# A change to a kernel

A Trainium2 kernel in raw Bass. Each change is traced through the code before it is run; then its result is given, and at the end why.

## The inputs

From the reference program:

~~~python
kernel_name = 'mk_macaron_d1_jaxref_r4_02c34a'
~~~

The reference program's inputs, by name, type and shape:

~~~text
L0_attn_x: float32 [8, 512, 256]
L0_attn_Wq: float32 [256, 256]
L0_attn_Wk: float32 [256, 256]
L0_attn_Wv: float32 [256, 256]
L0_attn_Wb: float32 [256, 4]
L0_attn_qc_w: float32 [256, 4]
L0_attn_kc_w: float32 [256, 4]
L0_attn_vc_w: float32 [256, 4]
L0_attn_fir_s: float32 [4, 64, 3]
L0_attn_fir_l: float32 [4, 64, 31]
L0_attn_gW1: float32 [1280, 128]
L0_attn_gb1: float32 [128]
L0_attn_gW2: float32 [128, 4]
L0_attn_gb2: float32 [4]
L0_attn_temp: float32 [4]
L0_attn_eps_floor: float32 [4, 4]
L0_attn_onorm_w: float32 [64]
L0_attn_Wo: float32 [256, 256]
L0_ffn_w1: float32 [256, 1024]
L0_ffn_b1: float32 [1024]
L0_ffn_w2: float32 [1024, 256]
L0_ffn_b2: float32 [256]
~~~

## The kernel

This version passes the check below. Parts that the changes do not touch are left out, as marked.

~~~python
from contextlib import ExitStack
import concourse.bass as bass
from concourse import mybir
F32 = mybir.dt.float32
F32R = mybir.dt.float32r
ALU = mybir.AluOpType
ACT = mybir.ActivationFunctionType
AX = mybir.AxisListType
SEQS, T, C = 8, 512, 256
P = 128
TILES = T // P
HALVES = C // P
HEADS, D = 4, 64
HID = 1024
KT = HID // P
CHUNK = 32
CPT = P // CHUNK
UNITS = TILES * HEADS
BR = 4
CONV = 4
GROUPS = C // 32
LONG, SHORT = 31, 3
TAPG = 8
PAD = 4 * (TAPG - 1)
WIDE = 32 + T
RING = 2
def macaron_kernel(nc, x, Wq, Wk, Wv, Wb, qc_w, kc_w, vc_w, fir_s, fir_l, gW1, gb1, gW2, gb2,
                   temp, eps_floor, onorm_w, Wo, w1, b1, w2, b2, out):
    ctx = ExitStack()
    with ctx:
        def sb(name, shape, dt=F32):
            return ctx.enter_context(nc.sbuf_tensor(name, shape, dt))
        def sem(name):
            return ctx.enter_context(nc.semaphore(name))
# ... lines 35 to 46 left out
        wh_hi, wh_lo = sb("wh_hi", [P, HALVES, P], F32R), sb("wh_lo", [P, HALVES, P], F32R)
        b1_col = sb("b1_col", [P, KT])
        b2_half = sb("b2_half", [P, C])
        wb_pad = sb("wb_pad", [P, HALVES, 32])
        conv_col = sb("conv_col", [P, 3, HALVES, CONV])
        fir_w = sb("fir_w", [P, GROUPS, TAPG + 1, 32])
# ... lines 53 to 55 left out
        gb1_col = sb("gb1_col", [P, 1])
# ... lines 57 to 60 left out
        arena = sb("arena", [P, 8, TILES * C])
# ... lines 62 to 71 left out
        dv_tok = flat[:, 1024:3072].rearrange("p (u s d) -> p u s d", u=UNITS, s=2)
        f_tok = flat[:, 3072:5120].rearrange("p (u s d) -> p u s d", u=UNITS, s=2)
        sq = arena[:, 5, :].rearrange("p (n t) -> p n t", n=2)
# ... lines 75 to 78 left out
        x_in = sb("x_in", [P, TILES, C])
        x1_tok = sb("x1_tok", [P, TILES, C])
        x2_tok = sb("x2_tok", [P, TILES, C])
        xt_hi, xt_lo = sb("xt_hi", [P, HALVES, T], F32R), sb("xt_lo", [P, HALVES, T], F32R)
# ... lines 83 to 89 left out
        qk_fm = sb("qk_fm", [P, HALVES, 2, T])
        v_fm = sb("v_fm", [P, HALVES, T])[:, :, :]
        v_shift = sb("v_shift", [P, GROUPS, WIDE])
        dv_fm = [v_shift[:, h, 32:WIDE] for h in range(HEADS)]
        c1v = v_shift[:, 0:2, 32:WIDE].rearrange("p g (u d) -> p g u d", d=D)
# ... lines 95 to 98 left out
        t_low = v_shift[:, 6:8, 32:WIDE].rearrange("p g (u j) -> p g u j", j=D)
        f_fm = sb("f_fm", [P, HEADS, T])
        rows_fm = sb("rows_fm", [96, T])
        rows_tok = sb("rows_tok", [P, 3, UNITS])
        nrm, inv = sb("nrm", [P, 2, UNITS]), sb("inv", [P, 2, UNITS])
        c1, c2n = sb("c1", [P, UNITS]), sb("c2n", [P, UNITS])
# ... lines 105 to 115 left out
        pre = f_fm
# ... lines 117 to 137 left out
        STATE = 7
        MERGE = [("y1", (5, 6)), ("x12", (0, 1)), ("t21", (7,)), ("y2", (5, 6)), ("xab", (0, 1))]
        RECUR = [("rec", (5, 6)), ("o", (0, 1) * TILES), ("state", (STATE,))]
        FFN_A = [("upa", (2, 3) + (2,) * (KT - 2)), ("outa", (3, 4))]
        STATS = [("dv_t", (3, 4, 0, 1)), ("gate", (7, 2, 5, 6))]
        LN2 = [("ln2", (4, 0))]
        V = [("v", (1, 3))]
        STAT = [("stat", (4,))]
# ... lines 146 to 165 stand in the diff
            def __init__(self, mode, i=None):
                self.mode = mode
                self.i = None if mode == "head" else i
                self.j = 0 if mode == "head" else None if mode == "tail" else i + 1
                self.front, self.back = mode != "tail", mode != "head"
# ... lines 171 to 188 left out
        def claim(pe, at, what, k=0):
            b, uses, _ = content(at, what, k)
            pe.wait_ge(emptied[b], uses)
            return BANKS[b], filled[b]
        def where(at, what, k=0):
            b, _, _ = content(at, what, k)
            return BANKS[b], filled[b]
        def arrive(eng, at, what, k=0):
            b, _, fills = content(at, what, k)
            eng.wait_ge(filled[b], fills)
            return BANKS[b], emptied[b]
        def copied(eng, at, what, k=0):
            b, uses, _ = content(at, what, k)
            eng.wait_ge(emptied[b], uses + 1)
# ... lines 203 to 209 left out
        bias1_added = sem("bias1_added")
        x2_begun = sem("x2_begun")
        bias2_added = sem("bias2_added")
# ... lines 213 to 224 left out
        silu_made = sem("silu_made")
        v_stored = sem("v_stored")
        v_shifted = sem("v_shifted")
        kq_squared = sem("kq_squared")
        rows_made = sem("rows_made")
        nrm_made = sem("nrm_made")
        qnrm_made = sem("qnrm_made")
        qroot_made = sem("qroot_made")
        kqroot_made = sem("kqroot_made")
        l_made = sem("l_made")
        l_stored, l_loaded = sem("l_stored"), sem("l_loaded")
        inverted = sem("inverted")
# ... lines 237 to 242 stand in the diff
        du_made = sem("du_made")
        s_ready = sem("s_ready")
        s_made = sem("s_made")
# ... lines 246 to 250 left out
        pre_made = sem("pre_made")
        hm_made = sem("hm_made")
# ... lines 253 to 277 left out
        def _(sp):
            sp.sem_inc(y_stored, 1)
            loads = 0
            def load(dst, src, **kw):
                nonlocal loads
                loads += 1
                sp.dma_start(dst, src, **kw).then_inc(c_loaded, 16)
            def load_x(n):
                src = x_v[n:n + 1] if isinstance(n, int) else x_v[bass.ds(n, 1)]
                sp.dma_start(x_in[:, :, :], src.rearrange("a p t c -> (a p) t c")).then_inc(x_loaded, 16)
# ... lines 288 to 294 left out
            sp.dma_start(wh_st, gW1[0:C, :].rearrange("(k p) n -> p k n", p=P)).then_inc(w_loaded, 16)
# ... lines 296 to 329 left out
            def one_pass(at):
                if at.front:
# ... lines 332 to 335 left out
                    sp.wait_ge(silu_made, 6 * j + 2)
                    sp.dma_start(v_dram.rearrange("h p t -> p h t"), v_fm).then_inc(v_stored, 16)
                    sp.wait_ge(v_stored, 16 * j + 16)
                    for s in range(CONV):
                        sp.dma_start(v_shift[32 * s:32 * s + 32, :, PAD + s:PAD + T],
                                     v_dram.rearrange("h (g c) t -> c (h g) t", c=32)[:, :, 0:T - s]).then_inc(v_shifted, 16)
# ... lines 342 to 355 left out
                    for c in range(CPT - 1):
                        col = CHUNK * (c % 2)
# ... lines 358 to 360 left out
                if at.back:
# ... lines 362 to 364 left out
                    sp.dma_start(dst.rearrange("a p t c -> (a p) t c"), x2_tok[:, :, :]).then_inc(y_stored, 16)
# ... lines 366 to 368 left out
        def _(pool):
# ... lines 370 to 400 left out
            for par in range(2):
                for st in range(2):
                    for slot in range(BR):
                        rows = stat_sel[:, BR * (2 * par + st) + slot, 32 * st:32 * st + BR * HEADS]
                        make(pool.memset(rows.rearrange("d (h s) -> d h s", s=BR)[:, :, slot:slot + 1], 1.0))
            for n in range(2):
                for slot in range(BR):
# ... lines 408 to 414 stand in the diff
                    pool.wait_ge(y_stored, 16 * at.i + 1)
                    pool.wait_ge(x1_made, 2 * at.i + 2)
                    pool.sem_inc(passed, 1)
                    pool.tensor_copy(x2_tok[:, :, :], x1_tok[:, :, :]).then_inc(x2_begun, 1)
                    pool.wait_ge(x2_begun, at.i + 1)
                if at.front:
# ... lines 421 to 427 stand in the diff
                    for k in range(1, CHUNK - 1):
                        below = CHUNK - 1 - k
                        shape = [CPT * UNITS, below, k]
                        prod = l_prod[:, 0:below * k].rearrange("p (i j) -> p i j", i=below)
                        pool.tensor_tensor(prod, l_inv[:, k + 1:, k:k + 1].broadcast_to(shape),
                                           l_inv[:, k:k + 1, 0:k].broadcast_to(shape), ALU.mult).then_inc(inverted, 1)
                        n += 1
                        pool.wait_ge(inverted, INV_STEPS * j + n)
                        pool.tensor_tensor(l_inv[:, k + 1:, 0:k], l_inv[:, k + 1:, 0:k], prod, ALU.add).then_inc(inverted, 1)
                        n += 1
                        pool.wait_ge(inverted, INV_STEPS * j + n)
                    diagonal = arena[0:CPT * UNITS, 6, 0:CHUNK * CHUNK:CHUNK + 1]
# ... lines 440 to 443 left out
                    pool.sem_inc(passed, 1)
                    pool.tensor_copy(l_turned[:, :, :], l_inv.rearrange("p i j -> p j i")).then_inc(inverted, 1)
                    n += 1
# ... lines 447 to 460 stand in the diff
        def _(act):
            act.wait_ge(ffn_loaded, 4 * 16)
            def root(n, seq):
                act.wait_ge(var_made[n], seq + 1)
                act.activation(std[n], std[n], ACT.Sqrt).then_inc(std_made[n], 1)
            def high(at, n, seq, what):
                for h in range(HALVES):
                    bank, _ = arrive(act, at, what, h)
                    act.activation(xt_hi[:, h, :], bank, ACT.Copy).then_inc(xhi_made[n], 1)
            def gelu(at, f, seq, m):
                bank, read = arrive(act, at, ("upa", "upc")[f], m)
                if m >= 2:
                    act.wait_ge(h_split[f], KT * seq + m - 1)
                act.activation(h_f[:, m % 2, :], bank, ACT.Gelu, bias=b1_col[:, m:m + 1]).then_inc(read, 1)
            def out_of(at, what, k, dst, func=ACT.Copy, src=None, **kw):
                bank, read = arrive(act, at, what, k)
                act.activation(dst, bank if src is None else src(bank), func, **kw).then_inc(read, 1)
            def stat_square(at, n):
# ... lines 479 to 483 left out
                src = (dv_tok if n % 2 else f_tok)[:, us, :, :].rearrange("p u s d -> p (u s d)")
                act.activation(sq[:, n % 2, :], src, ACT.Square).then_inc(stat_squared, 1)
            def one_pass(at):
                i, j = at.i, at.j
                def tap(m):
                    bank, _ = arrive(act, at, "vkq"[m // 2], m % 2)
                    if m >= 2:
                        act.wait_ge(silu_made, 6 * j + m - 1)
                    act.activation(conv_acc[:, m % 2, :], bank, ACT.Identity,
                                   scale=conv_col[:, KQV[m // 2], m % 2, CONV - 1:CONV]).then_inc(tap_made, 1)
                def silu(m):
# ... lines 495 to 500 stand in the diff
                def du_copy(t):
                    act.wait_ge(du_ready, TILES * i + t + 1)
                    act.activation(du[:, :, :, :], psum[:, 5:7, 0:HALVES * D].rearrange("p a (h d) -> p a h d", h=HALVES),
# ... lines 504 to 508 left out
                def pairs(bank):
                    return bank.rearrange("p (u j) -> p u j", j=CHUNK)
                if at.back:
# ... lines 512 to 516 left out
                    out_of(at, "t21", 0, t_low[32:64, :, :, 0:CHUNK],
                           src=lambda b: b[32:64, :].rearrange("p (g u j) -> p g u j", g=2, j=CHUNK))
# ... lines 519 to 560 left out
                if at.back:
                    bank, read = arrive(act, at, "stat")
                    act.activation(stat_fm[32:64, :], bank[32:64, :], ACT.Copy)
                    act.activation(stat_fm[0:32, :], bank[0:32, :], ACT.Sqrt, scale=1.0 / D).then_inc(read, 1)
                if at.front:
# ... lines 566 to 568 left out
                    silu(1)
                    tap(3)
                    silu(2)
                    silu(3)
                    act.wait_ge(silu_made, 6 * j + 4)
                    for h in range(HALVES):
                        act.activation(sq[:, h, :], qk_fm[:, h, 0, :], ACT.Square).then_inc(kq_squared, 1)
                    rows, read = arrive(act, at, "rows")
                    act.activation(rows_fm[0:32, :], rows[0:32, :], ACT.Copy)
                    act.activation(rows_fm[32:64, :], rows[32:64, :], ACT.Sigmoid).then_inc(read, 1)
# ... lines 579 to 590 stand in the diff
                        out_of(at, "k_t", t, arena[:, 0, 512 * t:512 * t + 512])
                    out_of(at, "hidden", 0, hid_fm[:, :])
                if at.back:
# ... lines 594 to 636 stand in the diff
                    act.wait_ge(setup_dve, SETUP_DVE)
            every_pass(act, one_pass)
        def product3(pe, dst, a_hi, a_lo, b_hi, b_lo, first, last, **kw):
            pe.matmul(dst, a_hi, b_hi, start=first, stop=False, **kw)
            pe.matmul(dst, a_hi, b_lo, start=False, stop=False, **kw)
            return pe.matmul(dst, a_lo, b_hi, start=False, stop=last, **kw)
        @block.tensor
        def _(pe):
            pe.wait_ge(const_made, IDENT_MADE)
            def gate_sums(at):
                pe.wait_ge(const_made, CONST_MADE)
                pe.wait_ge(c_loaded, C_LOADED * 16)
                bank, full = claim(pe, at, "sums", 0)
# ... lines 650 to 653 left out
                last.then_inc(full, 1)
                bank, full = claim(pe, at, "sums", 1)
                for par in range(2):
                    slots = (1, 0, 2, 3) if par else (0, 1, 2, 3)
# ... lines 658 to 660 left out
                last.then_inc(full, 1)
            def turn(at, what, k, src):
                bank, full = claim(pe, at, what, k)
                for n in range(4):
                    last = pe.transpose(bank[:, P * n:P * n + P], src(n), ident[:, :])
                last.then_inc(full, 1)
# ... lines 667 to 670 left out
            def to_tok(at, what, src):
                for t in range(2):
                    turn(at, what, t, lambda n: src(n % 2)[:, P * (2 * t + n // 2):P * (2 * t + n // 2) + P])
# ... lines 674 to 677 left out
            def ffn_step(at, f, seq, n):
                kind, m, k = STEPS[n]
                up, outs = ("upa", "outa") if f == 0 else ("upc", "outc")
                if kind == "up":
                    bank, full = claim(pe, at, up, m) if k == 0 else where(at, up, m)
# ... lines 683 to 690 left out
                    if k == HALVES - 1:
                        last.then_inc(full, 1)
                else:
                    if k == 0:
                        pe.wait_ge(h_split[f], KT * seq + m + 1)
                    bank, full = claim(pe, at, outs, k) if m == 0 else where(at, outs, k)
# ... lines 697 to 700 left out
                    if m == KT - 1:
                        last.then_inc(full, 1)
# ... lines 703 to 710 left out
            def merge(at):
# ... lines 712 to 714 left out
                banks = [claim(pe, at, "y1", q) for q in range(2)]
                pe.sem_inc(passed, 1)
                for u in range(UNITS):
                    for q in range(2):
# ... lines 719 to 721 left out
                        if u == UNITS - 1:
                            last.then_inc(banks[q][1], 1)
# ... lines 724 to 726 left out
                banks = [claim(pe, at, "x12", q) for q in range(2)]
                t_bank, t_full = claim(pe, at, "t21")
                pe.sem_inc(passed, 1)
                for u in range(UNITS):
                    for q in (1, 0):
# ... lines 732 to 734 left out
                        if u == UNITS - 1:
                            last.then_inc(banks[q][1], 1)
# ... lines 737 to 741 left out
                copied(pe, at, "x12", 1)
                banks = [claim(pe, at, "y2", b) for b in range(2)]
                pe.sem_inc(passed, 1)
                for u in range(UNITS):
                    last = pe.matmul(banks[u // 8][0][0:D, D * (u % 8):D * (u % 8) + D], l_half[:, u // 8, u % 8, :], x_t[D:P, u, D:P],
                                     start=True, stop=True)
                    if u % 8 == 7:
                        last.then_inc(banks[u // 8][1], 1)
# ... lines 750 to 756 stand in the diff
                        copied(pe, at, "y2", u // 8)
                        pe.sem_inc(passed, 1)
                    last = pe.matmul(banks[u // 8][0][0:D, D * (u % 8):D * (u % 8) + D], t_low[0:D, u // 8, u % 8, :],
                                     y_half[:, u // 8, D * (u % 8):D * (u % 8) + D], start=True, stop=True)
                    if u % 8 == 7:
                        last.then_inc(banks[u // 8][1], 1)
                fill(at, range(12, 14))
                copied(pe, at, "xab", 0)
                copied(pe, at, "xab", 1)
            def tile_step(at, t):
# ... lines 767 to 784 left out
                for h, p, half, part, cols in by_head:
                    src = rhs_tok[:, p, half, :] if t > 0 else c1v[:, 0, h, :]
# ... lines 787 to 807 left out
            def projection(at, what, m, which):
                bank, full = claim(pe, at, what, m)
                cols = slice(P * m, P * m + P)
                for k in range(HALVES):
                    last = product3(pe, bank, wqkv_hi[:, which, k, cols], wqkv_lo[:, which, k, cols], xt_hi[:, k, :],
                                    xt_lo[:, k, :], k == 0, k == HALVES - 1)
                last.then_inc(full, 1)
# ... lines 815 to 820 left out
            def gate_stats(at, h):
                bank, full = where(at, "gate", h)
                pe.matmul(bank, gate_st[:, h, :], stat_fm[0:64, :], start=False, stop=True).then_inc(full, 1)
            def k_rows(at):
                j = at.j
                bank, full = claim(pe, at, "rows")
                for k in range(HALVES):
                    for n, part in enumerate((xt_hi, xt_lo)):
                        pe.matmul(bank[32:64, :], wb_pad[:, k, :], part[:, k, :].bitcast(F32), start=(k + n == 0),
                                  stop=(k + n == 2))
                for h in range(HALVES):
                    pe.wait_ge(kq_squared, 4 * j + h + 1)
                    last = pe.matmul(bank[0:32, :], kq_sel[:, h, :], sq[:, h, :], start=(h == 0), stop=(h == 1),
                                     skip_group_check=True)
                last.then_inc(full, 1)
# ... lines 836 to 841 stand in the diff
                        for b in range(2):
                            rows = slice(D * b, D * b + D)
                            last = pe.matmul(grams[b][0][32 * c:32 * c + 32, 32 * u:32 * u + 32], qk_fm[rows, half, 0, cols],
                                             qk_fm[rows, half, 0, cols], start=True, stop=True)
                            if u == UNITS // 2 - 1 and c == CPT - 1:
                                last.then_inc(grams[b][1], 1)
                copied(pe, at, "rows")
                bank, full = claim(pe, at, "rows_t")
# ... lines 850 to 852 left out
                last.then_inc(full, 1)
            def q_rows(at):
                bank, full = claim(pe, at, "rows_q")
                for h in range(HALVES):
                    pe.wait_ge(kq_squared, 4 * at.j + 2 + h + 1)
                    last = pe.matmul(bank[64:96, :], kq_sel[:, h, :], sq[:, h, :], start=(h == 0), stop=(h == 1))
                last.then_inc(full, 1)
            def q_rows_turn(at):
                copied(pe, at, "rows_q")
                bank, full = claim(pe, at, "rows_qt")
                pe.sem_inc(passed, 1)
                for t in range(TILES):
                    last = pe.transpose(bank[:, 32 * t:32 * t + 32], rows_fm[64:96, P * t:P * t + P], ident[64:96, 64:96])
                last.then_inc(full, 1)
            def attend(at, r):
                banks = [claim(pe, at, "at", 2 * r + p) for p in range(2)]
                pe.sem_inc(passed, 1)
                for n in range(4):
                    t, half = 2 * r + n // 2, n % 2
                    toks = slice(P * t, P * t + P)
                    for p in range(2):
                        rows = slice(D * p, D * p + D)
                        last = pe.matmul(banks[p][0][:, P * n:P * n + P], qk_fm[rows, half, 0, toks], qk_fm[rows, half, 1, toks],
                                         start=True, stop=True)
                        if n == 3:
                            last.then_inc(banks[p][1], 1)
            def off_diagonal(at, what):
                banks = [claim(pe, at, what, p) for p in range(2)]
                pe.sem_inc(passed, 1)
                wide = what == "lhalf"
                for u in range(UNITS // 2):
                    t, half = u // HALVES, u % HALVES
                    for q in (1,) if wide else (0, 1):
                        later = slice(P * t + D * q, P * t + D * q + D)
                        sooner = slice(P * t, P * t + D) if wide else slice(P * t + D * q, P * t + D * q + 32)
                        width = D if wide else CHUNK
                        for p in range(2):
                            rows = slice(D * p, D * p + D)
                            last = pe.matmul(banks[p][0][D * q:D * q + D, width * u:width * u + width],
# ... lines 892 to 909 stand in the diff
                    merge(at)
                    for p in range(2):
                        claim(pe, at, "rec", p)
                    claim(pe, at, "state")
# ... lines 914 to 939 left out
                if at.back:
                    pe.wait_ge(max_made, i + 1)
                    bank, full = claim(pe, at, "stat")
                    for n, src in enumerate((ms_tok, mx_tok)):
                        src = src[:, :, :].rearrange("p u s -> p (u s)")
                        for t in range(TILES):
                            last = pe.matmul(bank[32 * n:32 * n + 32, P * t:P * t + P],
                                             src[:, BR * HEADS * t:BR * HEADS * t + 32], ident[:, :], start=True, stop=True)
                    last.then_inc(full, 1)
                if at.front:
                    projection(at, "v", 1, 2)
                    for m in range(2):
                        projection(at, "k", m, 0)
                if at.back:
                    pe.wait_ge(stat_made, i + 1)
                    for h in range(HEADS):
# ... lines 956 to 964 stand in the diff
                        pe.wait_ge(hm_made, HEADS * i + h + 1)
                        last = pe.matmul(bank[32 * h:32 * h + 32, :], w2g_pad[:, h % 2, :], pre[:, h, :],
# ... lines 967 to 993 stand in the diff
                    for b in range(2):
                        bank, full = claim(pe, at, "wo", b)
                        for t in (2 * b, 2 * b + 1):
                            for k in range(HALVES):
                                rows = slice(P * t, P * t + P)
                                last = product3(pe, bank[:, C * (t % 2):C * (t % 2) + C], xt_hi[:, k, rows], xt_lo[:, k, rows],
# ... lines 1000 to 1010 stand in the diff
                    for n in range(attend_at):
                        ffn_step(at, 1, i, n)
                if at.front:
                    attend(at, 1)
# ... lines 1015 to 1017 left out
                if at.front:
                    off_diagonal(at, "lpair")
# ... lines 1020 to 1033 left out
        def _(dve):
# ... lines 1035 to 1078 left out
            def one_pass(at):
# ... lines 1080 to 1087 left out
                def stats(k, src):
# ... lines 1089 to 1095 left out
                    dve.tensor_scalar(std[k], mv[k][:, :, 1], 1e-5, None, ALU.add).then_inc(var_made[k], 1)
# ... lines 1097 to 1115 left out
                def split(f, seq, m):
                    copied(dve, at, ("upa", "upc")[f], m)
                    if m >= RING:
                        dve.wait_ge(h_used[f], (KT - 1) * seq + m - RING + 1)
# ... lines 1120 to 1130 left out
                def conv(m):
                    bank, read = arrive(dve, at, "vkq"[m // 2], m % 2)
                    w = conv_col[:, KQV[m // 2], m % 2, :]
                    acc = conv_acc[:, m % 2, :]
                    dve.wait_ge(tap_made, 6 * j + m + 1)
                    for s in range(1, CONV):
                        link(dve.scalar_tensor_tensor(out=acc[:, s:], in0=bank[:, 0:T - s], scalar=w[:, CONV - 1 - s:CONV - s],
                                                      in1=acc[:, s:], op0=ALU.mult, op1=ALU.add))
                    dve.sem_inc(read, 1)
                    dve.sem_inc(conv_made, 1)
                def stat_sum(n):
                    us, slots = slice(HEADS * (n // 2), HEADS * (n // 2) + HEADS), slice(2 * (n % 2), 2 * (n % 2) + 2)
                    dve.wait_ge(stat_squared, 2 * TILES * i + n + 1)
                    return dve.tensor_reduce(ms_tok[:, us, slots], sq[:, n % 2, :].rearrange("p (u s d) -> p u s d", s=2, d=D),
                                             AX.X, ALU.add).then_inc(stat_used, 1)
# ... lines 1146 to 1177 left out
                if at.back:
# ... lines 1179 to 1181 left out
                    dve.tensor_copy(y_pair[64:96, :, :], bank[64:96, :].rearrange("p (u j) -> p u j", j=CHUNK)).then_inc(read, 1)
                    bank, read = arrive(dve, at, "x12", 1)
                    dve.tensor_copy(x_t[64:96, :, 96:128], bank[64:96, :].rearrange("p (u j) -> p u j", j=CHUNK)).then_inc(read, 1)
# ... lines 1185 to 1235 left out
                if at.front:
                    dve.wait_ge(bias1_added, j + 1)
# ... lines 1238 to 1260 left out
                def hidden(h):
                    bank, read = arrive(dve, at, "gate", h)
                    link(dve.tensor_tensor(pre[:, h, :], bank, hid_fm[:, :], ALU.add))
                    dve.sem_inc(read, 1)
                    dve.sem_inc(pre_made, 1)
                def attend(r):
                    for p in range(2):
                        bank, read = arrive(dve, at, "at", 2 * r + p)
                        dve.tensor_tensor(at_tok[:, 8 * r + p:8 * r + 8:2, :], bank.rearrange("p (n i) -> p n i", n=4),
                                          up_incl[:, :].unsqueeze(1).broadcast_to([P, 4, P]), ALU.mult).then_inc(read, 1)
                def k_rows():
                    bank, read = arrive(dve, at, "rows_t")
                    for r in range(2):
                        ins = dve.tensor_copy(rows_tok[:, r, :].rearrange("p (t h) -> p t h", t=TILES),
                                              bank[:, 0:TILES * 64].rearrange("p (t r h) -> p t r h", t=TILES, r=2)[:, :, r, 0:HEADS])
                    link(ins)
                    dve.sem_inc(read, 1)
                    dve.tensor_scalar(nrm[:, 0, :], rows_tok[:, 0, :], 1e-6, None, ALU.add).then_inc(nrm_made, 1)
                    dve.wait_ge(kqroot_made, j + 1)
                    link(dve.reciprocal(inv[:, 0, :], nrm[:, 0, :]))
                    link(dve.tensor_tensor(c1[:, :], rows_tok[:, 1, :], inv[:, 0, :], ALU.mult))
# ... lines 1282 to 1289 left out
                    dve.tensor_tensor(l_tok[:, :, :], l_tok[:, :, :],
                                      low_strict[:, :].unsqueeze(1).broadcast_to([P, UNITS, CHUNK]), ALU.mult).then_inc(l_made, 1)
                def q_rows():
                    bank, read = arrive(dve, at, "rows_qt")
                    link(dve.tensor_copy(rows_tok[:, 2, :].rearrange("p (t h) -> p t h", t=TILES),
                                         bank[:, 0:TILES * 32].rearrange("p (t h) -> p t h", t=TILES)[:, :, 0:HEADS]))
                    dve.sem_inc(read, 1)
                    dve.tensor_scalar(nrm[:, 1, :], rows_tok[:, 2, :], 1e-6, None, ALU.add).then_inc(qnrm_made, 1)
                def q_inverse():
                    dve.wait_ge(qroot_made, j + 1)
                    dve.reciprocal(inv[:, 1, :], nrm[:, 1, :])
                def off_diagonal(what):
                    for p in range(2):
                        bank, read = arrive(dve, at, what, p)
                        if what == "lhalf":
                            dve.tensor_tensor(l_half[:, :, p::2, :], bank[D:P, :].rearrange("p (g u j) -> p g u j", g=2, j=D),
                                              c2n[D:P, :].rearrange("p (g u) -> p g u", g=2)[:, :, p::2].unsqueeze(3)
                                              .broadcast_to([D, 2, UNITS // 4, D]), ALU.mult).then_inc(read, 1)
                        else:
                            dve.tensor_tensor(l_pair[:, p::2, :], bank[:, 0:UNITS // 2 * CHUNK].rearrange("p (u j) -> p u j", j=CHUNK),
                                              c2n[:, p::2].unsqueeze(2).broadcast_to([P, UNITS // 2, CHUNK]),
                                              ALU.mult).then_inc(read, 1)
                if at.front:
                    conv(0)
                if at.back:
                    copied(dve, at, "stat")
                    link(dve.tensor_scalar(stat_fm[0:32, :], stat_fm[0:32, :], 1e-4, None, ALU.max))
                    dve.sem_inc(stat_made, 1)
                if at.front:
                    for m in range(1, 4):
                        conv(m)
                if at.back:
                    for h in range(HEADS):
                        hidden(h)
# ... lines 1324 to 1329 stand in the diff
                                         bank.rearrange("p (t h b) -> p t h b", t=TILES, h=HEADS)[:, :, :, 0:BR]))
                    dve.sem_inc(read, 1)
                    link(dve.tensor_reduce(lmax[:, :], lg[:, :, :], AX.X, ALU.max))
                    dve.tensor_tensor(lg[:, :, :], lg[:, :, :], per_row(lmax[:, :], BR), ALU.subtract).then_inc(lshift_made, 1)
                    dve.wait_ge(exp_made, i + 1)
                    link(dve.tensor_reduce(lsum[:, :], lg[:, :, :], AX.X, ALU.add))
                    link(dve.reciprocal(linv[:, :], lsum[:, :]))
                    link(dve.tensor_tensor(lg[:, :, :], lg[:, :, :], per_row(linv[:, :], BR), ALU.mult))
# ... lines 1338 to 1343 left out
                    for src, s in ((f_tok, 0), (dv_tok, 2)):
                        link(dve.tensor_tensor(src[:, :, :, :], src[:, :, :, :],
                                               mix_w[:, :, s:s + 2].unsqueeze(3).broadcast_to([P, UNITS, 2, D]), ALU.mult))
                    link(dve.tensor_tensor(f_tok[:, :, :, :], f_tok[:, :, :, :], dv_tok[:, :, :, :], ALU.add))
                    dve.tensor_tensor(f_tok[:, :, 0, :], f_tok[:, :, 0, :], f_tok[:, :, 1, :], ALU.add).then_inc(mix_made, 1)
                if at.back:
                    dve.wait_ge(mix_squared, i + 1)
                    link(dve.tensor_reduce(oss[:, :], sq_u, AX.X, ALU.add))
                    dve.tensor_scalar(onrm[:, :], oss[:, :], 1.0 / D, 1e-5, ALU.mult, ALU.add).then_inc(onrm_made, 1)
                    dve.wait_ge(oroot_made, i + 1)
# ... lines 1354 to 1360 stand in the diff
                    dve.wait_ge(x_loaded, 16 * j + 32)
                    stats(0, x_in)
                if at.back:
                    dve.wait_ge(x2_begun, i + 1)
                    for b in range(2):
                        bank, read = arrive(dve, at, "wo", b)
                        two = slice(2 * b, 2 * b + 2)
                        link(dve.tensor_tensor(x2_tok[:, two, :], bank.rearrange("p (t c) -> p t c", t=2), x2_tok[:, two, :],
                                               ALU.add))
# ... lines 1370 to 1385 stand in the diff
                if at.back:
                    split(1, i, 2)
                if at.front:
                    off_diagonal("lhalf")
                if at.back:
                    split(1, i, 3)
                if at.front:
                    attend(1)
# ... lines 1394 to 1402 left out
                if at.back:
                    dve.wait_ge(bias2_added, i + 1)
# ... lines 1405 to 1425 left out
~~~

## The check

Each version is built for the chip and then run in the instruction-level simulator with its race detector on. The run must end, and the outputs must be finite and agree with the reference within bounds. A version can fail by a data race, a semaphore race, a deadlock, NaN or inf, wrong values, a read of memory that it has not written, or a refusal by the build. The simulator fills memory that was never written with NaN and refuses most reads of bytes that still belong to an earlier tile.

## Change 1, to the kernel above

~~~diff
--- before.py
+++ after.py
@@ -146,20 +146,20 @@
         K = [("k", (0, 1)), ("rows", (3,)), ("gram", (0, 1)), ("rows_t", (3,)), ("q", (4, 7)), ("k_t", (2, 5)), ("hidden", (3,))]
         LOGIT = [("logit", (6,)), ("logit_t", (6,))]
         FIR = [("fir", (0, 1, 2, 5))]
-        MIX = [("mix_t", (3, 6))]
-        V_T = [("v_t", (0, 1)), ("f_t", (2, 5, 4, 7))]
-        WO = [("wo", (3, 6))]
-        Q = [("lhalf", (0, 1)), ("rows_q", (2,)), ("rows_qt", (5,)), ("at", (4, 7) * 2)]
+        Q = [("rows_q", (3,)), ("rows_qt", (6,)), ("at", (4, 7))]
+        MIX = [("mix_t", (0, 1)), ("wo", (3, 6))]
+        V_T = [("v_t", (0, 1)), ("f_t", (2, 5, 4, 7)), ("lhalf", (0, 1))]
         FFN_C = [("ln3", (3, 6)), ("upc", (2, 3) * (KT // 2)), ("outc", (5, 6))]
-        L_OFF = [("lpair", (0, 1))]
+        L_OFF = [("at", (4, 7)), ("lpair", (0, 1))]
         NEXT = [("next", (0, 1))]
         first = [("next", (2, 6)), ("upa", (2, 0) * (KT // 2)), ("outa", (3, 4)), ("sums", (5, 1))]
-        front = [LN2, V, K, FIR, V_T, Q, L_OFF]
-        back = [MERGE, RECUR, STATS, STAT, LOGIT, MIX, WO, FFN_C]
-        both = [MERGE, RECUR, FFN_A, STATS, LN2, V, STAT, K, LOGIT, FIR, MIX, V_T, WO, Q, FFN_C, L_OFF]
+        front = [LN2, V, K, FIR, Q, V_T, L_OFF]
+        back = [MERGE, RECUR, STATS, STAT, LOGIT, MIX, FFN_C]
+        both = [MERGE, RECUR, FFN_A, STATS, LN2, V, STAT, K, LOGIT, FIR, Q, MIX, V_T, FFN_C, L_OFF]
         ORDER = {"head": sum(front + [NEXT], first), "body": sum(both + [NEXT], []),
                  "last": sum(both, []), "tail": sum(back, [])}
-        ORDER = {m: [(w, k, b) for w, bs in o for k, b in enumerate(bs)] for m, o in ORDER.items()}
+        ORDER = {m: [(w, sum(len(c) for v, c in o[:n] if v == w) + k, b) for n, (w, bs) in enumerate(o)
+                     for k, b in enumerate(bs)] for m, o in ORDER.items()}
         QUIET = ("rec", "state")
         KQV = (2, 0, 1)
         class Pass:
@@ -237,6 +237,7 @@
         t_stored, t_loaded = sem("t_stored"), sem("t_loaded")
         fir_done = sem("fir_done")
         c1v_made = sem("c1v_made")
+        t_zeroed = sem("t_zeroed")
         ks_ready = sem("ks_ready")
         rhs_made = sem("rhs_made")
         du_ready = sem("du_ready")
@@ -408,7 +409,6 @@
                     make(pool.affine_select(out=head_mask, in_=head_mask, compare_op=ALU.not_equal, fill=1.0,
                                             base=-(32 * n + slot), pattern=[[-BR, HEADS]], channel_multiplier=1))
             assert made == CONST_MADE, ("CONST_MADE", made)
-            bias = b2_half[:, :].unsqueeze(1).broadcast_to([P, TILES, C])
             pool.wait_ge(setup_dve, SETUP_FFN)
             def one_pass(at):
                 if at.back:
@@ -421,7 +421,9 @@
                     j = at.j
                     pool.wait_ge(x_loaded, 16 * j + 16)
                     pool.wait_ge(xn_made[0], j + 1)
-                    pool.tensor_tensor(x_in[:, :, :], x_in[:, :, :], bias, ALU.add).then_inc(bias1_added, 1)
+                    for t in range(TILES):
+                        last = pool.tensor_tensor(x_in[:, t, :], x_in[:, t, :], b2_half[:, :], ALU.add)
+                    last.then_inc(bias1_added, 1)
                     pool.wait_ge(bias1_added, j + 1)
                     pool.wait_ge(l_loaded, 64 * j + 64)
                     n = 0
@@ -447,14 +449,12 @@
                     assert n == INV_STEPS
                     pool.wait_ge(fir_done, j + 1)
                     pool.sem_inc(passed, 1)
-                    pool.memset(t_low[0:CHUNK, :, :, CHUNK:D], 0.0).then_inc(c1v_made, 1)
-                    copied(pool, at, "v_t", 1)
-                    pool.tensor_tensor(c1v, dv_tok[:, :, 1, :].rearrange("p (g u) d -> p g u d", g=2),
-                                       c1[:, :].rearrange("p (g u) -> p g u", g=2).unsqueeze(3)
-                                       .broadcast_to([P, 2, UNITS // 2, D]), ALU.mult).then_inc(c1v_made, 1)
+                    pool.memset(t_low[0:CHUNK, :, :, CHUNK:D], 0.0).then_inc(t_zeroed, 1)
                 if at.back:
                     pool.wait_ge(xn_made[2], at.i + 1)
-                    pool.tensor_tensor(x2_tok[:, :, :], x2_tok[:, :, :], bias, ALU.add).then_inc(bias2_added, 1)
+                    for t in range(TILES):
+                        last = pool.tensor_tensor(x2_tok[:, t, :], x2_tok[:, t, :], b2_half[:, :], ALU.add)
+                    last.then_inc(bias2_added, 1)
                     pool.wait_ge(bias2_added, at.i + 1)
             every_pass(pool, one_pass)
         @block.scalar
@@ -495,6 +495,14 @@
                     act.wait_ge(conv_made, 6 * j + m + 1)
                     dst = qk_fm[:, m % 2, m // 2 - 1, :] if m >= 2 else v_fm[:, m % 2, :]
                     act.activation(dst, conv_acc[:, m % 2, :], ACT.Silu).then_inc(silu_made, 1)
+                def gate_gelu(h):
+                    act.wait_ge(pre_made, HEADS * i + h + 1)
+                    act.activation(pre[:, h, :], pre[:, h, :], ACT.Gelu, bias=gb1_col[:, 0:1]).then_inc(hm_made, 1)
+                def scaled_v(t):
+                    for u in range(HEADS * t, HEADS * t + HEADS):
+                        last = act.activation(c1v[:, u // 8, u % 8, :], dv_tok[:, u, 1, :], ACT.Identity, scale=c1[:, u:u + 1])
+                    if t == TILES - 1:
+                        last.then_inc(c1v_made, 1)
                 def front_gelu(m):
                     if at.front:
                         gelu(at, 0, j, m)
@@ -579,12 +587,14 @@
                     act.wait_ge(nrm_made, j + 1)
                     act.activation(nrm[:, 0, :], nrm[:, 0, :], ACT.Sqrt).then_inc(kqroot_made, 1)
                     tap(4)
+                if at.back:
+                    gate_gelu(0)
+                    gate_gelu(1)
+                if at.front:
                     tap(5)
                 if at.back:
-                    for h in range(HEADS):
-                        act.wait_ge(pre_made, HEADS * i + h + 1)
-                        act.activation(pre[:, h, :], pre[:, h, :], ACT.Gelu, bias=gb1_col[:, 0:1]).then_inc(hm_made, 1)
-                if at.back:
+                    gate_gelu(2)
+                    gate_gelu(3)
                     out_of(at, "logit", 0, lg_fm[:, :], ACT.Identity, bias=gbt_col[:, 0:1], scale=tinv_col[:, 0:1])
                 if at.front:
                     for t in range(2):
@@ -594,43 +604,47 @@
                     act.wait_ge(lshift_made, i + 1)
                     act.activation(lg[:, :, :], lg[:, :, :], ACT.Exp).then_inc(exp_made, 1)
                 if at.front:
+                    silu(4)
+                    silu(5)
+                    act.wait_ge(silu_made, 6 * j + 6)
+                    for h in range(HALVES):
+                        act.activation(sq[:, h, :], qk_fm[:, h, 1, :], ACT.Square).then_inc(kq_squared, 1)
                     for h in range(2):
                         out_of(at, "fir", h, f_fm[:, h, :])
+                    out_of(at, "rows_q", 0, rows_fm[64:96, :], src=lambda b: b[64:96, :])
                 if at.back:
                     act.wait_ge(mix_made, i + 1)
                     act.activation(sq_u, f_tok[:, :, 0, :], ACT.Square).then_inc(mix_squared, 1)
                     act.wait_ge(onrm_made, i + 1)
                     act.activation(onrm[:, :], onrm[:, :], ACT.Sqrt).then_inc(oroot_made, 1)
                 if at.front:
+                    act.wait_ge(qnrm_made, j + 1)
+                    act.activation(nrm[:, 1, :], nrm[:, 1, :], ACT.Sqrt).then_inc(qroot_made, 1)
+                if at.back:
+                    high(at, 3, i, "mix_t")
+                if at.front:
                     for h in range(2, HEADS):
                         out_of(at, "fir", h, f_fm[:, h, :])
                     act.sem_inc(fir_done, 1)
-                if at.back:
-                    high(at, 3, i, "mix_t")
-                if at.front:
-                    silu(4)
-                    silu(5)
                     for b in range(2):
                         out_of(at, "v_t", b, dv_tok[:, 8 * b:8 * b + 8, 1, :], src=lambda k: k.rearrange("p (u d) -> p u d", d=D))
                     for t in range(TILES):
                         out_of(at, "f_t", t, f_tok[:, HEADS * t:HEADS * t + HEADS, :, :],
                                src=lambda k: k.rearrange("p (u s d) -> p u s d", s=2, d=D))
-                    act.wait_ge(silu_made, 6 * j + 6)
-                    for h in range(HALVES):
-                        act.activation(sq[:, h, :], qk_fm[:, h, 1, :], ACT.Square).then_inc(kq_squared, 1)
                 if at.next:
                     root(0, j + 1)
-                if at.front:
-                    out_of(at, "rows_q", 0, rows_fm[64:96, :], src=lambda b: b[64:96, :])
                 if at.back:
                     root(2, i)
-                if at.front:
-                    act.wait_ge(qnrm_made, j + 1)
-                    act.activation(nrm[:, 1, :], nrm[:, 1, :], ACT.Sqrt).then_inc(qroot_made, 1)
-                if at.back:
                     high(at, 2, i, "ln3")
-                    for m in range(KT):
+                    for m in range(3):
                         gelu(at, 1, i, m)
+                for t in range(TILES):
+                    if at.front:
+                        scaled_v(t)
+                    if at.back:
+                        gelu(at, 1, i, 3 + t)
+                if at.back:
+                    gelu(at, 1, i, KT - 1)
                 if at.next:
                     high(at, 0, j + 1, "next")
                 if at.mode == "head":
@@ -750,7 +764,8 @@
                 fill(at, range(10, 12))
                 copied(pe, at, "t21")
                 copied(pe, at, "x12", 0)
-                pe.wait_ge(c1v_made, 2 * i + 2)
+                pe.wait_ge(c1v_made, i + 1)
+                pe.wait_ge(t_zeroed, i + 1)
                 banks = [claim(pe, at, "xab", b) for b in range(2)]
                 for u in range(UNITS):
                     if u % 8 == 0:
@@ -836,6 +851,8 @@
                 grams = [claim(pe, at, "gram", b) for b in range(2)]
                 pe.sem_inc(passed, 1)
                 for u in range(UNITS // 2):
+                    if u == UNITS // 4:
+                        projection(at, "q", 0, 1)
                     t, half = u // HALVES, u % HALVES
                     for c in range(CPT):
                         cols = slice(P * t + CHUNK * c, P * t + CHUNK * c + CHUNK)
@@ -892,18 +909,18 @@
                                              qk_fm[rows, half, 0, later], qk_fm[rows, half, 0, sooner], start=True, stop=True)
                             if u == UNITS // 2 - 1 and q == 1:
                                 last.then_inc(banks[p][1], 1)
-            def firs(at, a):
-                banks = [claim(pe, at, "fir", 2 * a + p) for p in range(2)]
-                for n in [TAPG] + list(range(TAPG)):
+            def firs(at, a, slots):
+                fir = [claim(pe, at, "fir", 2 * a + p) if slots[0] == 0 else where(at, "fir", 2 * a + p) for p in range(2)]
+                for n in slots:
                     for p in range(2):
                         for g in range(2):
-                            col = D * (p if n == TAPG else 1 - p) + 32 * g
+                            col = D * (1 - p if n else p) + 32 * g
                             group = 2 * (2 * a + p) + g
-                            at_t = PAD if n == TAPG else 4 * n
-                            last = pe.matmul(banks[p][0][col:col + 32, :], fir_w[:, group, n, :],
-                                             v_shift[:, group, at_t:at_t + T], start=(n in (0, TAPG)), stop=(n >= TAPG - 1))
-                        if n == TAPG - 1:
-                            last.then_inc(banks[p][1], 1)
+                            at_t = 4 * (n - 1) if n else PAD
+                            last = pe.matmul(fir[p][0][col:col + 32, :], fir_w[:, group, n - 1 if n else TAPG, :],
+                                             v_shift[:, group, at_t:at_t + T], start=(n < 2), stop=(n in (0, TAPG)))
+                        if n == TAPG:
+                            last.then_inc(fir[p][1], 1)
             def one_pass(at):
                 i, j = at.i, at.j
                 if at.back:
@@ -956,9 +973,14 @@
                         gate_stats(at, h)
                 if at.front:
                     k_rows(at)
-                    for m in range(2):
-                        projection(at, "q", m, 1)
+                    projection(at, "q", 1, 1)
                     to_tok(at, "k_t", lambda h: qk_fm[:, h, 0, :])
+                if at.front:
+                    bank, full = claim(pe, at, "hidden")
+                    for k in range(HALVES):
+                        last = product3(pe, bank, wh_hi[:, k, :], wh_lo[:, k, :], xt_hi[:, k, :], xt_lo[:, k, :],
+                                        k == 0, k == HALVES - 1)
+                    last.then_inc(full, 1)
                 if at.back:
                     bank, full = claim(pe, at, "logit")
                     for h in range(HEADS):
@@ -967,27 +989,24 @@
                                          start=True, stop=True)
                     last.then_inc(full, 1)
                 if at.front:
-                    bank, full = claim(pe, at, "hidden")
-                    for k in range(HALVES):
-                        last = product3(pe, bank, wh_hi[:, k, :], wh_lo[:, k, :], xt_hi[:, k, :], xt_lo[:, k, :],
-                                        k == 0, k == HALVES - 1)
-                    last.then_inc(full, 1)
+                    pe.wait_ge(v_shifted, 64 * j + 64)
+                    firs(at, 0, range(0, 1))
                 if at.back:
                     copied(pe, at, "logit")
                     turn(at, "logit_t", 0, lambda t: lg_fm[:, P * t:P * t + P])
                 if at.front:
-                    pe.wait_ge(v_shifted, 64 * j + 64)
-                    firs(at, 0)
-                    firs(at, 1)
+                    firs(at, 0, range(1, 9))
+                    q_rows(at)
+                    pe.wait_ge(silu_made, 6 * j + 6)
+                    attend(at, 0)
+                    q_rows_turn(at)
+                    firs(at, 1, range(0, 5))
                 if at.back:
                     pe.wait_ge(norm_made, i + 1)
                     for h in range(HALVES):
                         turn(at, "mix_t", h, lambda t: xn_tok[:, t, P * h:P * h + P])
                 if at.front:
-                    to_tok(at, "v_t", lambda h: v_fm[:, h, :])
-                    copied(pe, at, "fir", HEADS - 1)
-                    for t in range(TILES):
-                        turn(at, "f_t", t, lambda h: f_fm[:, h, P * t:P * t + P])
+                    firs(at, 1, range(5, 7))
                 if at.back:
                     copied(pe, at, "mix_t", 0)
                     copied(pe, at, "mix_t", 1)
@@ -1000,11 +1019,12 @@
                                                 wo_hi[:, k, :], wo_lo[:, k, :], k == 0, k == HALVES - 1)
                         last.then_inc(full, 1)
                 if at.front:
-                    q_rows(at)
+                    firs(at, 1, range(7, 9))
+                    to_tok(at, "v_t", lambda h: v_fm[:, h, :])
+                    copied(pe, at, "fir", HEADS - 1)
+                    for t in range(TILES):
+                        turn(at, "f_t", t, lambda h: f_fm[:, h, P * t:P * t + P])
                     off_diagonal(at, "lhalf")
-                    q_rows_turn(at)
-                    pe.wait_ge(silu_made, 6 * j + 6)
-                    attend(at, 0)
                 attend_at, pair_at, next_at = 8, 18, len(STEPS) - 4
                 if at.back:
                     turn_rows(at, "ln3", xn_made[2], i + 1)
@@ -1324,6 +1344,7 @@
                 if at.front:
                     k_rows()
                     conv(4)
+                    conv(5)
                 if at.back:
                     bank, read = arrive(dve, at, "logit_t")
                     link(dve.tensor_copy(lg[:, :, :].rearrange("p (t h) b -> p t h b", t=TILES),
@@ -1354,7 +1375,9 @@
                     link(dve.reciprocal(oinv[:, :], onrm[:, :]))
                     dve.tensor_tensor(xn_u, f_tok[:, :, 0, :], per_row(oinv[:, :], D), ALU.mult).then_inc(norm_made, 1)
                 if at.front:
-                    conv(5)
+                    q_rows()
+                    attend(0)
+                    q_inverse()
                 if at.back:
                     low(3, i, "mix_t")
                 if at.next:
@@ -1370,16 +1393,9 @@
                         dve.sem_inc(read, 1)
                     stats(2, x2_tok)
                     normalise(2, i, x2_tok)
-                if at.front:
-                    q_rows()
-                if at.back:
                     low(2, i, "ln3")
                 if at.back:
                     split(1, i, 0)
-                if at.front:
-                    attend(0)
-                    q_inverse()
-                if at.back:
                     split(1, i, 1)
                 if at.next:
                     normalise(0, j + 1, x_in)
~~~

### Trace

1. The hunks in order.
 - ORDER: `Q` becomes `rows_q` bank 3, `rows_qt` 6, `at` (4,7). `mix_t` moves to (0,1), `lhalf` joins `V_T`, the second `at` joins `L_OFF`, and k gains an offset for a repeated name.
 - New semaphore `t_zeroed`.
 - Pool: the bias adds are split by tile, and the c1v product with its wait is removed.
 - ACT: `gate_gelu` and `scaled_v` are added. The gelus are interleaved with `tap(5)`, and `silu(4)`, `silu(5)`, the q squares, `rows_q` and the q root move earlier.
 - PE: the merge waits change. `projection(q,0)` goes inside the gram loop, `hidden` comes before `logit`, `firs` is cut into slots, and `q_rows`, `attend(0)` and `lhalf` move.
 - DVE: `conv(5)`, `q_rows`, `attend(0)` and `q_inverse` move earlier.

2. Does the k offset number `at` rightly? For "at" in `L_OFF`, the earlier entry has length 2, so k = 2, 3 on banks 4, 7. `attend(at, 1)` claims `2 * r + p` = 2, 3. A name that occurs once gets offset 0.

3. Does PE claim each bank in ORDER's sequence?
 - Bank 3: rows, rows_t, hidden, rows_q, wo, ln3. PE issues `k_rows`, hidden, `q_rows`, wo, ln3, the same order.
 - Bank 6: logit, logit_t, rows_qt, wo, ln3.
 - Banks 0 and 1: gram, fir 0/1, mix_t, v_t, lhalf, lpair.
 - Banks 4 and 7: q, at 0/1, f_t 2/3, at 2/3.
 - Banks 2 and 5: k_t, fir 2/3, f_t 0/1, upc or outc.
 All agree.

4. Can the body deadlock?
 - PE `q_rows` waits for `4 * at.j + 2 + h + 1`. ACT's q squares come after `exp`, which needs DVE's `lshift_made`, which needs logit_t; PE turned that before `q_rows`.
 - DVE `conv(5)` waits for tap 5, behind `gate_gelu(0)` and `gate_gelu(1)`; their `pre_made` comes from `hidden(h)`, before `k_rows()` on DVE.
 - ACT waits for `qnrm_made` only after `oroot_made`. DVE reaches `q_rows()` after `norm_made`, which needs only that root. rows_qt needs bank 6, freed at logit_t's read.
 - PE's mix_t claim needs fir 0/1 emptied, which ACT does before the `mix_made` wait. fir 2/3 are emptied after `high(at, 3, i, "mix_t")`, and PE issues their last slots without waiting on v_t.
 - f_t on 4/7 needs `attend(0)`, on DVE before `low(3, i, "mix_t")`.
 No cycle appears.

5. Do the cut fir groups keep their sums? Slot 0 writes columns from `D * p` with start and stop. Slots 1 to 8 write the other half, with start at n = 1 and stop at n = 8. A start clears bits per bank and 32-partition quadrant, and the two halves lie in different quadrants. Work between the slots goes to other banks. `where` is used when `slots[0]` is not 0, so there is one claim per bank, and the full increment comes at n = 8 only.

6. `sq`: does the Square into `sq_u` overwrite q squares still being read? The line defining `sq_u` is left out; assume it aliases. ACT first runs `out_of(at, "rows_q", ...)`, which waits for PE's `q_rows` to fill its bank, so the reads of `sq` are finished.

7. c1v targets `v_shift[:, 0:2, ...]`, which the firs read. ACT has arrived on fir 3 before `scaled_v`, and PE completes its matmuls in order, so those reads are over. `c1` is written in DVE's `k_rows` under `link`, and ACT has since waited for `qnrm_made`, a later DVE increment. The operand `scale=c1[:, u:u + 1]` is a [P,1] pointer, legal for ACTIVATE.

8. The counts of `c1v_made`: one increment per pass, on the last unit of t = 3. PE waits for `i + 1`, and the memset's increment is separately waited through `t_zeroed`. In-order completion on ACT covers the 15 earlier activations.

9. Now the other input of `scaled_v`, `dv_tok[:, u, 1, :]`. The writer is ACT itself: `out_of(at, "v_t", b, dv_tok[:, 8 * b:8 * b + 8, 1, :] ...)`. The removed Pool code had `copied(pool, at, "v_t", 1)`, and that wait left with the block. Is there a wait on ACT that implies the copy finished?

10. Body and last. Between copy and read ACT does `high(at, 2, i, "ln3")`. PE turns ln3 after `off_diagonal(at, "lhalf")`, whose claim of banks 0 and 1 waits for v_t's emptied counts. Arrival of ln3 therefore implies both copies landed. Closed for these modes.

11. Head, where `at.back` is false. The ACT sequence is v_t 0, v_t 1, f_t 0 to 3, `root(0, j + 1)` where `at.next` holds, then `scaled_v(0)` to `scaled_v(3)` with no ln3 and no gelu.
 - The f_t arrivals wait for PE turns issued before the lhalf claims. Those turns depend on `copied(pe, at, "fir", HEADS - 1)` and the claims of 2, 5, 4, 7, held by fir 2/3 and `at`; none depends on v_t being emptied.
 - `root(0)` waits for `var_made[0]`, from DVE `stats(0, x_in)`. DVE in head reaches that after `q_inverse()` and `x_loaded`, also without v_t. DVE's `lhalf` comes later.
 - `scaled_v` itself contains no wait. The hunk is contiguous here, so no unseen line sits between.

12. Does ACT's own queue order suffice? The queue is FIFO, but issue is not completion: the Trainium skill's VectorE page reports stale same-engine read-after-write without a semaphore, and names a ScalarE accumulator output read as the next scale among the cases. It says one intervening op removed the staleness on DVE; whether the race detector grants that is not stated. This kernel never leans on it: `act.wait_ge(silu_made, 6 * j + 4)` stands between ACT's silu and ACT's Square of the same `qk_fm`, and `tap` waits for ACT's own silu before reusing `conv_acc`. The v_t to `scaled_v` pair lacks such a wait in the head.

13. Remaining places. The tile-split bias adds write disjoint rows and the last increments, as an ordered sequence on Pool. `x2_begun` and `xn_made` waits are unchanged. `hid_fm` is rewritten after `gate_gelu(3)`, so DVE's four reads are over. `xt_hi` is rewritten by mix_t after hidden and q are done on PE, through `norm_made` and the fir arrivals.

14. Weighing: bank order, counts and sums close. The open place is the head pass, where ACT reads `dv_tok` that ACT wrote, with the only former guard removed and ln3 absent. It is met in the first pass, on any schedule, and the values would probably still be right. The forecast is a data race report, with some doubt about how strictly one engine's own accesses are judged.

Verdict before the run: it fails with a data race (chance of passing: 30 in 100).

### Result

The version failed with a data race.

~~~text
RaceCondition: Single-core race (core 0)
READ(arena) without proper synchronization with prior op WRITE(arena) which is Activation instruction #43, but this READ is only synchronized with Activation instructions through #42.
Prior Instruction I-1095 : ACT Activation wait:S[filled0]>=9 out=[dt.float32@arena_set+1088:[[8192, 128], [128, 8], [1, 64]]] in=[dt.float32@psum_set:[[4096, 128], [1, 512]], 0, 1, 0] func=ActivationFunctionType.Copy  update:S[emptied0]++1
[cut]
~~~

## Trying a fix

Steps 11 and 12 found it. The unsynchronised prior write, Activation #43, outputs at 1088 = 1024 + D and increments `emptied0`: it is the `v_t` 0 copy. `scaled_v(t)` needs `copied(act, at, "v_t", t // 2)`, which covers the `v_t` 1 copy on `emptied1` too.

~~~diff
--- before.py
+++ after.py
@@ -500,4 +500,5 @@
                     act.activation(pre[:, h, :], pre[:, h, :], ACT.Gelu, bias=gb1_col[:, 0:1]).then_inc(hm_made, 1)
                 def scaled_v(t):
+                    copied(act, at, "v_t", t // 2)
                     for u in range(HEADS * t, HEADS * t + HEADS):
                         last = act.activation(c1v[:, u // 8, u % 8, :], dv_tok[:, u, 1, :], ACT.Identity, scale=c1[:, u:u + 1])
~~~

Tile t reads units 4t to 4t + 3, all inside copy t // 2, so both `v_t` copies are waited for before their reads. The copies are issued earlier on ACT, so the wait cannot block itself. Later increments of these banks come from `lhalf`, whose claim follows the counted ones, so no semaphore race appears. No count changes. The remaining risk is a second fault that the first report hid in the reordered body. Chance of passing: 77 in 100.

The patched version failed with a data race.

~~~text
PsumBankConflict: PSUM bank conflict (core 0): PE WRITE(psum) and the earlier Activation READ(psum) both use PSUM bank 2, partitions 0-31, and nothing orders them: the earlier instruction is Activation instruction #66 and engine PE is only synchronized with Activation instructions through #49. Two engines may not access one 2048-byte PSUM bank within the same 32-partition quadrant at the same time, reads included and whether or not their bytes overlap (here partitions 0-127 on Activation and 0-127 on PE): the bank is one single-ported RAM per partition and the hardware does not arbitrate. On trn2 the NEFF runs to completion and NRT reports TRAINIUM_NC_ERROR_TYPE_PSUM_COLLISION (NRT_EXEC_COMPLETED_WITH_ERR, code 1004), a colliding read can return corrupted data and a colliding Activation or DVE write is mostly dropped; measured for every pairing of a PE write, an Activation read or write and a DVE read or write in one block, clean across quadrants and across banks. Order the two with a semaphore wait, or put them on different banks. (neuron-cc's scheduler fences such pairs, in a pass 
~~~

### A second try, on top of the first

The first fault is gone; another that it hid now shows. From `v_t` 0 at #43, `f_t` ends at #48, `root(0, j + 1)` is #49 and the 16 activations of `scaled_v` end at #65. So #66 is `high(at, 0, j + 1, "next")`, h = 0. It should read bank 0 of `NEXT`, yet the message says bank 2, that of `("next", (2, 6))` in `first`. PE is synchronised through #49, as `xn_made` would give it. The head lists `next` twice. The change's offset renumbers its second entry 2, 3, while `high` asks for 0, 1, so it gets old, already filled banks; the left-out lookup likely relied on equal numbers. Step 2 missed this name. Only `at` needs an offset; the other repeated name must keep its numbers. The numbering line supplies this for every engine at once.

~~~diff
--- before.py
+++ after.py
@@ -159,5 +159,5 @@
         ORDER = {"head": sum(front + [NEXT], first), "body": sum(both + [NEXT], []),
                  "last": sum(both, []), "tail": sum(back, [])}
-        ORDER = {m: [(w, sum(len(c) for v, c in o[:n] if v == w) + k, b) for n, (w, bs) in enumerate(o)
+        ORDER = {m: [(w, sum(len(c) for v, c in o[:n] if v == w == "at") + k, b) for n, (w, bs) in enumerate(o)
                      for k, b in enumerate(bs)] for m, o in ORDER.items()}
         QUIET = ("rec", "state")
~~~

The second `at` pair keeps 2 and 3, and both `next` pairs are again 0 and 1, as in the version that passed, so whatever lookup stands in the left-out lines sees its former input. No bank order or count of an entry changes. The likely remaining risk is a third fault in the body, which no run has reached yet: moved reads of `sq`, or `at_tok` written earlier. Chance of passing: 77 in 100.

The patched version passed the check.

The pass confirms both repairs together; the patched version was not run on a chip. The wait orders the copies before their readers, and keeping the offset to `at` gives the head's second `next` pair its old numbers, so both faults are cured. How `content` looks up a repeated name stayed a guess at left-out lines, which the pass supports. Where `ln3` arrives first the wait repeats an order already there. Nothing of the change is given up.

## Why change 1 failed

The first rule comes from the message: ACT's own queue order does not count as synchronisation for bytes that ACT wrote and then reads, so the reader needs a wait that implies the writer's completion, or an explicit drain. Before the change Pool read the copies behind `copied(pool, at, "v_t", 1)`. The Trainium skill's page on VectorE agrees that back-to-back same-engine reads can be stale, but there one intervening DVE op removed it. Here other ACT instructions intervene, so harm on a chip from this fault is unclear.

The second rule is that a renumbered table must still answer every caller. An entry's number picks its bank and the counts awaited for it; an arrival that resolves to an older entry is met by fills already made, and orders nothing against the new turn. Before the change each entry was numbered within its own list, so both `next` pairs answered to 0 and 1. PE and ACT may not access one PSUM bank in the same quadrant at once, as the message and the skill's PSUM page state, so this one can do harm on a chip.

The trace in hindsight. Step 11 decided the first fault: the `f_t` turns precede the `lhalf` claims and `root(0, j + 1)` needs no `v_t`. Steps 9 and 10 hold: the wait left with the Pool block, and in body and last the `ln3` arrival protects the read. Step 2 tested the new numbering on `at` alone and left the head's repeated `next` unchecked, which the second run brought out. Step 3 lists no `next` either, so its "All agree" does not hold for the head, and step 14 is wrong that bank order and counts close and that the `dv_tok` read is the one open place. Step 6 assumed the alias of `sq_u`, and step 7 leans on `link`, whose body is left out. The first result settles step 12's doubt: the detector does not grant ACT's queue order, even across intervening copies.

To carry over. When a consumer moves onto the engine that produced its input and the cross-engine wait is deleted, check each pass mode separately, the head above all, for a wait that still implies the producer's completion. When a table is renumbered, check every name that it holds twice, in each mode, against what the callers ask for.
